# A change to a kernel

A Trainium2 kernel in raw Bass. Each change is traced through the code before it is run; then its result is given, and at the end why.

## The inputs

From the reference program:

~~~python
kernel_name = 'mk_gnn_resnorm_d2_gnn_r16_fe69d6'
_drawn_inputs = setup_inputs
def setup_inputs(seed: int=0):
    np.random.seed(seed)
    _w = jnp.asarray
    def _rec_inputs():
        import jax
        import jax.numpy as jnp
        _gk = jax.random.key(seed)
        x = -0.0004402 + 1 * jax.random.normal(jax.random.fold_in(_gk, 1), (6250, 16), jnp.float32)
        src = jax.random.randint(jax.random.fold_in(_gk, 2), (200000,), 0, 6250, jnp.int32)
        dst = jax.random.randint(jax.random.fold_in(_gk, 3), (200000,), 0, 6250, jnp.int32)
        _o = jnp.argsort(dst, stable=True)
        src = src[_o]
        dst = dst[_o]
        edge_attr_16 = -3.57403e-05 + 0.999761 * jax.random.normal(jax.random.fold_in(_gk, 12), (200000, 16), jnp.float32)
        return (x, src, dst, edge_attr_16)
    x, src, dst, edge_attr_16 = _rec_inputs()
    def _L0_gnn_setup():
        import jax, jax.numpy as jnp
        import numpy as np
        N_NODES = 1875
        N_EDGES = 18750
        IN_FEATS = 16
        OUT_FEATS = 16
        EDGE_DIM = 16
        key = jax.random.key(seed)
        ks = jax.random.split(key, 8)
        feat = jax.random.normal(ks[0], (N_NODES, IN_FEATS), dtype=jnp.float32)
        efeat = jax.random.normal(ks[1], (N_EDGES, EDGE_DIM), dtype=jnp.float32)
        W_msg = jax.random.normal(ks[2], (EDGE_DIM, IN_FEATS * OUT_FEATS), dtype=jnp.float32) * 0.1
        b_msg = jnp.zeros((IN_FEATS * OUT_FEATS,), dtype=jnp.float32)
        W_attn = jax.random.normal(ks[3], (EDGE_DIM, IN_FEATS * OUT_FEATS), dtype=jnp.float32) * 0.1
        b_attn = jnp.zeros((IN_FEATS * OUT_FEATS,), dtype=jnp.float32)
        src = jax.random.randint(ks[4], (N_EDGES,), 0, N_NODES, dtype=jnp.int32)
        dst = jax.random.randint(ks[5], (N_EDGES,), 0, N_NODES, dtype=jnp.int32)
        return {'feat': feat, 'efeat': efeat, 'W_msg': W_msg, 'b_msg': b_msg, 'W_attn': W_attn, 'b_attn': b_attn, 'src': src, 'dst': dst}
    _L0_gnn_all = _L0_gnn_setup()
    _L0_gnn_in = {k: v for k, v in _L0_gnn_all.items() if k in ('W_msg', 'b_msg', 'W_attn', 'b_attn')}
    del _L0_gnn_all
    def _L1_gnn_setup():
        import jax, jax.numpy as jnp
        import numpy as np
        N_NODES = 6250
        N_EDGES = 200000
        D_FEAT = 16
        key = jax.random.key(seed)
        k1, k2, k3 = jax.random.split(key, 3)
        x = jax.random.normal(k1, (N_NODES, D_FEAT), dtype=jnp.float32)
        edge_index = jax.random.randint(k2, (2, N_EDGES), 0, N_NODES, dtype=jnp.int64)
        edge_attr = jax.random.normal(k3, (N_EDGES, D_FEAT), dtype=jnp.float32)
        return {'x': x, 'edge_index': edge_index, 'edge_attr': edge_attr}
    _L1_gnn_all = _L1_gnn_setup()
    _L1_gnn_in = {k: v for k, v in _L1_gnn_all.items() if k in ()}
    del _L1_gnn_all
    return {'x': x, 'src': src, 'dst': dst, 'edge_attr_16': edge_attr_16, 'L0_gnn_W_msg': _L0_gnn_in['W_msg'], 'L0_gnn_b_msg': _L0_gnn_in['b_msg'], 'L0_gnn_W_attn': _L0_gnn_in['W_attn'], 'L0_gnn_b_attn': _L0_gnn_in['b_attn']}
def setup_inputs(seed=0):
    import zlib
    import numpy as np
    out = dict(_drawn_inputs(seed))
    spreads = {'L0_gnn_b_msg': (0.0, 0.1), 'L0_gnn_b_attn': (0.0, 0.1)}
    factors = {}
    for name, (base, spread) in spreads.items():
        noise = np.random.default_rng([zlib.crc32(name.encode()), seed]).standard_normal(out[name].shape)
        drawn = base * np.exp(spread * noise) if base else spread * noise
        out[name] = jnp.asarray(drawn.astype(out[name].dtype))
    for name, factor in factors.items():
        out[name] = (out[name] * factor).astype(out[name].dtype)
    return out
~~~

## The kernel

This version passes the check below. Parts that the changes do not touch are left out, as marked.

~~~python
import concourse.bass as bass
from concourse import mybir
from contextlib import ExitStack
import math
N = 6250
E = 200000
L = 8
NC = 49
NP = 128 * NC
EB = 512
NB = 391
EC = 1563
EP = 128 * EC
CH = 32
NQ = 49
NT = 239
NS = NT
ARENA = 47824
RC = 240
NR = 128 * RC
RW = 64
DW = 640
MW = 640
ZROW = NR + RC
K = 100
BIG = -1.0e35
NONE = 100000.0
PADS = -1.0e25
LOW = -3.0e38
WIDE = 880.0
NQE = 4
def plan(upto):
    done, t = [-5, -1], 0
    while len(done) < NQ:
        if upto(t + 1) >= min(CH * (len(done) + 1), EC):
            done.append(t)
        else:
            t += 1
    cover = [max(q for q in range(NQ) if done[q] + 5 <= t) for t in range(RC)]
    return upto, {t: q for q, t in enumerate(done)}, cover
FULL = plan(lambda t: min(EC, 64 + 8 * t))
RCAPS = [56, 45, 43, 41, 40, 40, 39, 38, 38, 37, 37, 36, 36, 35, 35, 35, 34, 34, 34, 33, 33, 33, 32, 32, 32, 32, 31, 31, 31,
         30, 30, 30, 30, 29, 29, 29, 28, 28, 28, 27, 27, 26, 26, 25, 25, 24, 23, 22]
RANKS = [1, 2, 3, 4, 5, 0] + list(range(6, NC - 1))
CAPS = [38] + [RCAPS[x] for x in RANKS]
CAND = 8
RK1 = NC - 1
MAIN = NC - 13
REST = NC - MAIN
BATCH = [(0, REST - 4), (REST - 4, REST - 2), (REST - 2, REST)]
DEG = [c + c % 2 for c in CAPS]
BINS = 64
LOB, HB = 21, 26
NBT = NB + 5
FAKE = 32 * (NP - N)
HALF = [0] + [12 + math.ceil(5.5 * math.sqrt(32 * c)) for c in range(1, NC + 1)]
WLO = max(h - 32 * c for c, h in enumerate(HALF))
CUTC = [1, CAND + 1, 28, NC + 1]
RUNLO = [WLO + 32 * c - HALF[c] for c in CUTC[0:3]]
RUNHI = [WLO + 32 * (c - 1) + HALF[c - 1] for c in CUTC[1:4]]
PART = [sum(c >= x for x in CUTC[1:3]) for c in range(NC + 1)]
BY_ACT = [c for c in range(1, NC + 1) if c % 5 in (2, 4)]
BY_DVE = [c for c in range(1, NC + 1) if c not in BY_ACT]
def sizes(d):
    return min((s for s in ([8] * e + [6] * f for e in range(9) for f in range(4)) if sum(s) == d), key=len)
GRP, FIRST, LAST = [], [], []
for k in range(NC):
    FIRST.append(len(GRP))
    for a, n in enumerate(sizes(DEG[k])):
        GRP.append((k, sum(sizes(DEG[k])[:a]), n, a))
    LAST.append(len(GRP) - 1)
NGR = len(GRP)
PAIR, FROM = [], []
for g in range(NGR):
    FROM.append(len(PAIR))
    PAIR += [(g, 2 * x) for x in range(GRP[g][2] // 2)]
FROM.append(len(PAIR))
RING = 64
AT, OLD, at, held = [], [], 0, []
for g in range(NGR):
    n = GRP[g][2]
    if at + n > RING:
        at = 0
    over = [h for h, lo, m in held if lo < at + n and at < lo + m]
    held = [(h, lo, m) for h, lo, m in held if h not in over] + [(g, at, n)]
    AT.append(at)
    OLD.append(max(over) if over else None)
    at += n
STEPS, MADE, USED, p, c = [], {}, {}, 0, 0
while c < NGR:
    i = len(STEPS)
    cons = c if MADE.get(LAST[GRP[c][0]], i) < i else None
    spare = cons is not None and p < NGR and i % 12 == 6 and c + 1 < NGR and p > LAST[GRP[c + 1][0]]
    prod = p if not spare and p < NGR and (OLD[p] is None or USED.get(OLD[p], i) <= i - 2) else None
    STEPS.append((prod, cons))
    if prod is not None:
        MADE[p] = i
        p += 1
    if cons is not None:
        USED[c] = i
        c += 1
CUTS = [(0, 16), (16, 32), (32, RK1)]
FR = 112
FAT, FOLD, at, held = [], [], 0, []
for g in range(NGR):
    k, n = GRP[g][0], GRP[g][2]
    if at + n > FR:
        at = 0
    over = [h for h, lo, m in held if lo < at + n and at < lo + m] + [LAST[k - 4]] * (k >= 4)
    held = [(h, lo, m) for h, lo, m in held if h not in over] + [(g, at, n)]
    FAT.append(at)
    FOLD.append(max(over) if over else None)
    at += n
SEGS = [[g] for g in range(LAST[0] + 1)]
for g in range(LAST[0] + 1, NGR):
    if GRP[g][0] < NC - 1 and g > FIRST[GRP[g][0]] and FAT[g] > FAT[g - 1]:
        SEGS[-1].append(g)
    else:
        SEGS.append([g])
HMS = [x + 1 for x, seg in enumerate(SEGS) for g in seg]
FINS = {USED[LAST[k]]: k for k in range(NC)}
NST = len(STEPS) + 4
NORMS = [p for p, c in STEPS].index(FIRST[MAIN + 4] + 2)
ADDS = [c for p, c in STEPS[-8:] if p is None]
def KEPT(n):
    return (n + 1) // 2
def gnn_kernel(nc, xt, dst, src, ea, eat, es, wc, cst, cst2, out):
    f32, bf16, i32 = mybir.dt.float32, mybir.dt.bfloat16, mybir.dt.int32
    ALU, ACT, AX = mybir.AluOpType, mybir.ActivationFunctionType, mybir.AxisListType
    RECD = nc.dram_tensor("rec_d", [EP, RW], i32, kind="Internal").ap()
    RTD = nc.dram_tensor("rt_d", [NR, 4], f32, kind="Internal").ap()
    NIDD = nc.dram_tensor("nid_d", [NR + 2], f32, kind="Internal").ap()
    E0D = nc.dram_tensor("e0_d", [NR], f32, kind="Internal").ap()
    CND = nc.dram_tensor("cn_d", [NR], f32, kind="Internal").ap()
    MKD = nc.dram_tensor("mk_d", [RC, MW], f32, kind="Internal").ap()
    FLD = nc.dram_tensor("fl_d", [2, RC], f32, kind="Internal").ap()
    FLGD = nc.dram_tensor("flg_d", [RC, L * 128], bf16, kind="Internal").ap()
    YD = nc.dram_tensor("y_d", [NP, 32], f32, kind="Internal").ap()
    DTD = nc.dram_tensor("dt_d", [ZROW + 1, DW], f32, kind="Internal").ap()
    ctx = ExitStack()
    with ctx:
# ... lines 142 to 189 left out
        SRC0 = prep([128, CAPS[0]], i32)
        KEY, KT, HOT = (prep([128, CAND]) for _ in range(3))
        KM, EC0 = (prep([128, 1]) for _ in range(2))
        RK = prep([128, RK1])
        WV = prep([1, 4])
        QE = EC // NQE + 1
        XLO = 16 * FR + 17 * max(DEG[0::3])
# ... lines 197 to 288 left out
        SCR = [EMF[:, 4096 + QW * i:4096 + QW * i + QW] for i in range(16)]
# ... lines 290 to 300 left out
        HGF = reg([128, 16 * FR])
# ... lines 302 to 304 left out
        XE = reg([128, 17 * sum(xtop)], i32)
# ... lines 306 to 349 left out
        names = """d_cs d_f d_w d_w2 d_sr d_i0 d_ini d_sc0 d_rl d_s1 d_tl d_mkd d_out d_xn d_fl d_fg d_lr d_fx
            v_hm v_ev v_x1 v_x3 v_tot v_id v_hist v_perm v_tab v_low v_M v_sa v_ln v_p v_pc v_q v_blk v_q0 v_e0 v_c a_c d_b0 d_wr d_c2 v_srch v_rr v_tr v_rb v_w v_gi
            v_mult v_tree v_rmax v_scan v_gm v_sub v_ex v_fx v_e v_var v_fin
            p_f p_o p_x p_y p_t p_T p_W p_mT p_S p_MB p_sum p_lr p_fx p_hist p_perm p_g
            a_w a_T a_exp a_mc a_dn a_z a_u a_r a_m a_ex a_fx
            g_m g_b d_sc d_x a_sq p_sq p_c p_v v_nrm a_x a_p a_out d_y d_yl d_yz v_xm d_xg v_ys d_ou v_ad""".split()
        S = {n: sem(n) for n in names}
        d_xi = [sem(f"d_xi{i}") for i in range(2)]
        d_hg = [sem(f"d_hg{i}") for i in range(2)]
        d_ro = [sem(f"d_ro{i}") for i in range(2)]
        d_bl = [sem(f"d_bl{i}") for i in range(8)]
        d_rec = [sem(f"d_rec{i}") for i in range(4)]
        d_mk = [sem(f"d_mk{i}") for i in range(3)]
        d_lt = [sem(f"d_lt{i}") for i in range(3)]
        d_st = [sem(f"d_st{i}") for i in range(4)]
        d_dt = [sem(f"d_dt{i}") for i in range(2)]
        d_xe = [sem(f"d_xe{i}") for i in range(3)]
        d_ea = [sem(f"d_ea{i}") for i in range(2)]
        d_h0 = [sem(f"d_h0_{a}") for a in range(LAST[0] + 1)]
        d_hl = [sem(f"d_hl{a}") for a in range(LAST[NC - 1] - FIRST[NC - 1] + 1)]
        d_h = [sem(f"d_h{i}") for i in range(4)]
        d_wr = [S["d_wr"], sem("d_wa"), sem("d_wb")]
        def runs(step, finish):
            for t in range(NT + 1):
                step(t, NT, FULL)
            finish(NT)
        def fork(eng, regular, general):
            over = eng.alloc_register(f"over_{eng.engine.value}")
            eng.wait_ge(S["v_tot"], 1)
            eng.reg_load(over, TOT[0:1, 0:1])
            with eng.If_lt(over, 1):
                regular()
            with eng.Else():
                general()
        def hg_sem(g):
            k, j0, n, a = GRP[g]
            return d_h0[a] if k == 0 else d_hl[a] if k == NC - 1 else d_h[k % 4]
        def hg_count(g):
            k, j0, n, a = GRP[g]
            if k in (0, NC - 1):
                return 16 * min(n, CAPS[k] - j0)
            return 16 * sum(CAPS[x] for x in range(1, k + 1) if x % 4 == k % 4)
        def em(g, lo=0, hi=None):
            hi = GRP[g][2] if hi is None else hi
            return EMR[:, 512 * (AT[g] + lo):512 * (AT[g] + hi)]
        def feat(g, lo=0, hi=None):
            k, j0, n, a = GRP[g]
            hi = n if hi is None else hi
            return HGF[:, 16 * (FAT[g] + lo):16 * (FAT[g] + hi)]
        def edge(k):
            lo = xoff[k % 3]
            return XE[:, lo:lo + 17 * DEG[k]].bitcast(f32).rearrange("p (j w) -> p j w", w=17)[:, :, 1:17]
        def part(k, lo, hi):
            return XP[:, roff[k % 2]:roff[k % 2] + DEG[k], lo:hi]
        def upper(x):
            return x.bitcast(bf16)[:, :, 1::2]
        def twice(x):
            return x.unsqueeze(2).broadcast_to([128, x.shape[1], 2, 16])
        block = ctx.enter_context(nc.Block())
        @block.sync
        def _(sp):
            sp.dma_start(FI[:, :], dst.rearrange("(b e) -> e b", e=EB)[0:1, 1:1 + NB],
                         allow_slow_non_contiguous=True).then_inc(S["d_f"], 16)
            sp.dma_start(CS[:, :], cst).then_inc(S["d_cs"], 16)
            sp.dma_start(WF[:, :], wc).then_inc(S["d_w"], 16)
            sp.dma_start(XL[:, :], xt[0:N, :].rearrange("(p c) w -> p (c w)", p=125)).then_inc(S["d_x"], 16)
            sp.dma_start(CS2[:, :], cst2).then_inc(S["d_c2"], 16)
            def features(q):
                n = min(QE, EC - QE * q)
                sp.dma_start(EAL[:, q % 2, 0:16 * n], eat[:, 16 * QE * q:16 * QE * q + 16 * n])\
                  .then_inc(d_ea[q % 2], 16)
            sp.wait_ge(d_wr[0], 16)
            features(0)
            sp.wait_ge(S["g_m"], 9)
            sp.dma_start(YD.rearrange("(p c) w -> p c w", c=NC), OUTR[:, :, :]).then_inc(S["d_yz"], 16)
            sp.wait_ge(S["d_yz"], 16)
            features(1)
            sp.wait_ge(S["a_w"], 2)
            sp.wait_ge(S["v_w"], 2)
            sp.wait_ge(S["g_m"], 2)
            for k, part in enumerate((0, 0, 0, 1, 1, 2)):
                sp.dma_start(WS[16 * k:16 * k + 16, :], WH[0:16, part, :]).then_inc(S["d_w2"], 16)
            for k in range(3):
                sp.dma_start(WS[96 + k:97 + k, :], WH[16:17, k, :]).then_inc(S["d_w2"], 16)
            sp.dma_start(WS[99:100, :], FLW[:, :]).then_inc(S["d_w2"], 16)
            for q in range(2, NQE):
                sp.wait_ge(S["a_sq"], q + 1)
                features(q)
            def regular():
                sp.wait_ge(S["d_y"], 16 * MAIN)
                sp.dma_start(XNN, xt[0:NP, :].rearrange("(p c) k -> p c k", c=NC)).then_inc(S["d_xn"], 16)
                sp.dma_start(YN[:, :, :], YD.rearrange("(p c) w -> p c w", c=NC)).then_inc(S["d_yl"], 16)
                sp.wait_ge(S["v_ln"], 1)
                for p0, p1 in ((0, 112), (112, 127)):
                    sp.dma_start(out[p0 * NC:p1 * NC, :].rearrange("(p c) k -> p c k", c=NC), XNN[p0:p1, :, :])\
                      .then_inc(S["d_out"], 16)
                sp.dma_start(out[127 * NC:N, :].unsqueeze(0), XNN[127:128, 0:N - 127 * NC, :]).then_inc(S["d_out"], 16)
                sp.wait_ge(S["d_out"], 48)
                sp.wait_ge(S["d_ou"], 16 * REST)
            def general():
                sp.wait_ge(S["v_srch"], 1)
                sp.dma_start(SR[:, 0:CH * (NQ - 1)].rearrange("p (q c) -> p q c", c=CH),
                             src[0:4096 * (NQ - 1)].rearrange("(q p c) -> p q c", p=128, c=CH)).then_inc(S["d_sr"], 16)
                sp.dma_start(SR[:, CH * (NQ - 1):EC], src[4096 * (NQ - 1):EP].rearrange("(p c) -> p c", p=128))\
                  .then_inc(S["d_sr"], 16)
                def load(q):
                    o, n = chunks[q]
                    if q >= 2:
                        sp.wait_ge(d_ro[q % 2], 16 * (q // 2))
                    sp.dma_start(RB[:, q % 2, 0:n, 0:16], ea[o:o + 128 * n, :].rearrange("(p c) k -> p c k", p=128))\
                      .then_inc(d_xi[q % 2], 16)
# ... lines 461 to 528 left out
                ends = DTD[0:NR, :].rearrange("(h t r) w -> t h r w", h=2, r=128)
                for h in range(2):
                    for k in range(2):
                        sp.dma_start(FLR[:, h, k, :], ends[:, h, 127 * k, :]).then_inc(S["d_lr"], 16)
                sp.wait_ge(S["a_fx"], 1)
                sp.dma_start(DTD[NR:NR + RC, :].rearrange("(h t) w -> t h w", h=2), FXS[:, :, :]).then_inc(S["d_fx"], 16)
                sp.wait_ge(S["v_fin"], 1)
                sp.dma_start(out[0:127 * NC, :].rearrange("(p c) k -> p c k", c=NC), Y2[0:127, :, :]).then_inc(S["d_out"], 16)
                sp.dma_start(out[127 * NC:N, :].unsqueeze(0), Y2[127:128, 0:N - 127 * NC, :]).then_inc(S["d_out"], 16)
                sp.wait_ge(S["d_out"], 32)
            fork(sp, regular, general)
        @block.gpsimd
        def _(g):
            g.memset(FLW[:, :], 0.0).then_inc(S["g_m"], 1)
            g.wait_ge(S["g_m"], 1)
            flv = FLW[:, :].rearrange("p (i a o) -> p i a o", a=2, o=16)
            g.memset(flv[:, :, 0, :], PADS).then_inc(S["g_m"], 1)
            g.memset(ONES[:, :], 1.0).then_inc(S["g_m"], 1)
            g.memset(LASTP[:, 0:1], 0.0).then_inc(S["g_m"], 1)
            g.wait_ge(S["g_m"], 4)
            g.memset(LT[96:99, :, :], 1.0).then_inc(S["g_m"], 1)
            g.wait_ge(S["g_m"], 5)
            g.memset(HGF[:, :], 0.0).then_inc(S["g_m"], 1)
            g.memset(NRM[:, :], 0.0).then_inc(S["g_m"], 1)
            g.memset(RAW[:, :], 0.0).then_inc(S["g_m"], 1)
            g.memset(OUTR[:, :, :], 0.0).then_inc(S["g_m"], 1)
            dv = dst.rearrange("(b e) -> b e", e=EB)
            g.wait_ge(S["v_q0"], 1)
            g.indirect_dma_start(BK[:, :], None, dv, bass.IndirectOffsetOnAxis(ap=QI[:, 0:1], axis=0)).then_inc(S["d_b0"], 16)
            g.wait_ge(S["v_e0"], 1)
            def run_of(x):
                g.indirect_dma_start(WRUN[x][:, :], None, dst.unsqueeze(1), bass.IndirectOffsetOnAxis(ap=RI[:, x:x + 1], axis=0))\
                 .then_inc(d_wr[x], 16)
            run_of(0)
            run_of(1)
            g.wait_ge(S["v_e0"], 2)
            g.indirect_dma_start(SRC0[:, :], None, src.unsqueeze(1), bass.IndirectOffsetOnAxis(ap=R0[:, 0:1], axis=0)).then_inc(S["d_b0"], 16)
            run_of(2)
            g.wait_ge(S["g_m"], 6)
            def gather(k, h):
                j0, n = GRP[h][1:3]
                for j in range(j0, min(j0 + n, CAPS[k])):
                    at = xoff[k % 3] + 17 * j
                    node = SRC0[:, j:j + 1] if k == 0 else XE[:, at:at + 1]
                    g.indirect_dma_start(feat(h, j - j0, j - j0 + 1), None, xt,
                                         bass.IndirectOffsetOnAxis(ap=node, axis=0)).then_inc(hg_sem(h), 16)
            def edges_of(k, start):
                lo = xoff[k % 3]
                g.indirect_dma_start(XE[:, lo:lo + 17 * DEG[k]], None, es,
                                     bass.IndirectOffsetOnAxis(ap=start, axis=0)).then_inc(d_xe[k % 3], 16)
            g.wait_ge(S["d_b0"], 32)
            gather(0, 0)
            edges_of(0, R0[:, 0:1])
            for h in range(1, LAST[0] + 1):
                gather(0, h)
            g.wait_ge(S["v_tab"], 1)
            edges_of(1, E0I[:, 1:2])
            g.wait_ge(d_xe[1], 16)
            gather(1, FIRST[1])
            def regular():
                def runs_of(k):
                    if k >= 3:
                        g.wait_ge(S["v_x1"], k - 2)
                        g.wait_ge(S["v_sa"], k - 2)
                        g.wait_ge(S["a_p"], 4 * (k - 3) + 3)
                        for h in range(FIRST[k - 3], LAST[k - 3] + 1):
                            g.wait_ge(hg_sem(h), hg_count(h))
                    edges_of(k, E0I[:, k:k + 1])
                def feats(k):
                    g.wait_ge(d_xe[k % 3], 16 * (k // 3 + 1))
                    for h in range(FIRST[k] + (k == 1), LAST[k] + 1):
                        if FOLD[h] is not None:
                            g.wait_ge(S["v_mult"], FROM[FOLD[h] + 1])
                        if h == FIRST[k] + 1 and k + 1 < NC:
                            runs_of(k + 1)
                        gather(k, h)
                g.wait_ge(S["d_yz"], 16)
                def results(k):
                    g.wait_ge(S["a_out"], k + 1)
                    g.wait_ge(S["v_sa"], k + 1)
                    g.indirect_dma_start(YD, bass.IndirectOffsetOnAxis(ap=NODE[:, k:k + 1], axis=0), OUTR[:, k, :], None)\
                     .then_inc(S["d_y"], 16)
                for k in range(1, NC):
# ... lines 612 to 744 left out
        def _(a):
# ... lines 746 to 759 left out
            def counts(lo, hi):
                for x in range(lo, hi):
                    c = BY_ACT[x]
                    if x == 0 or PART[c] != PART[BY_ACT[x - 1]]:
                        a.wait_ge(d_wr[PART[c]], 16)
# ... lines 765 to 776 left out
            def regular():
                def evac(g):
                    n = GRP[g][2]
# ... lines 780 to 783 left out
                def sums(k):
                    a.wait_ge(S["p_g"], LAST[k] + 1)
# ... lines 786 to 791 left out
                def weights(g):
                    k, j0, n, x = GRP[g]
# ... lines 794 to 796 left out
                def first(k):
                    d = DEG[k]
                    a.wait_ge(S["v_ev"], k + 1)
                    if k >= 2:
                        a.wait_ge(S["p_T"], LAST[k - 2] + 1)
# ... lines 802 to 806 left out
                def second(k):
                    a.wait_ge(S["v_x1"], k + 1)
                    if k >= 2:
                        a.wait_ge(S["p_T"], LAST[k - 2] + 1)
# ... lines 811 to 817 left out
                for i in range(NST + 1):
                    p, c = STEPS[i] if i < len(STEPS) else (None, None)
                    for k in range(1, NC):
                        if p == FIRST[k] - 4:
                            first(k)
                        if p == FIRST[k] - 3:
# ... lines 824 to 826 left out
                    if c is not None:
                        x, w, shift = weights(c)
                        a.wait_ge(S["v_M"], GRP[c][0] + 1)
# ... lines 830 to 907 left out
                    if g >= 1:
                        a.wait_ge(S["a_r"], 2 * g)
                    a.activation(LN.rearrange("p (c i o) -> p c i o", i=16, o=16), d[:, :, 0, :, :], ACT.Ln)\
                     .then_inc(S["a_r"], 1)
                    a.wait_ge(S["a_r"], 2 * g + 1)
                    if g >= 1:
                        a.wait_ge(S["v_e"], 5 * (g - 1) + 3)
                    a.activation(RR, LN, ACT.Exp, scale=-1.0).then_inc(S["a_r"], 1)
                for k in range(2):
                    a.wait_ge(S["v_var"], k + 1)
                    a.activation(ST[:, 2, :], ST[:, 1, :], ACT.Sqrt).then_inc(S["a_z"], 1)
            fork(a, regular, general)
        @block.tensor
        def _(pe):
            pe.wait_ge(S["d_cs"], 16)
            pe.wait_ge(S["v_p"], 1)
            pe.matmul(PMB[:, 0:NB], ONE, FF[:, :], start=True, stop=True).then_inc(S["p_f"], 1)
            pe.wait_ge(S["g_m"], 7)
            pe.wait_ge(S["a_sq"], 1)
            pe.matmul(PDR, ONES[0:17, :], WSQ[:, :], start=True, stop=True).then_inc(S["p_c"], 1)
            pe.wait_ge(S["v_id"], 1)
            def check(q):
                n = min(QE, EC - QE * q)
                pe.wait_ge(S["a_sq"], q + 3)
                for w in range(16):
                    i = pe.matmul(PW[:, q, 0:n], IDB[:, :], SQ[:, q % 2, w, 0:n], start=(w == 0), stop=(w == 15))
                i.then_inc(S["p_sq"], 1)
            def perm(x):
                pe.wait_ge(S["v_perm"], x + 1)
                for c in range(*CUTS[x]):
                    i = pe.matmul(PDN[:, 0:2 * NC], OHQ[:, c, :], RH[:, c, :, :].rearrange("p v k -> p (v k)"),
                                  start=(c == 0), stop=(c == RK1 - 1))
                return i
            pe.wait_ge(S["v_hist"], 1)
            pe.matmul(PMB[:, 0:HB], TRI, CNTB[:, :], start=True, stop=True)
            pe.matmul(PMB[:, HB:2 * HB], ONES[:, :], CNTB[:, :], start=True, stop=True).then_inc(S["p_hist"], 1)
            check(0)
            pe.wait_ge(S["v_hist"], 2)
            check(1)
            check(2)
            perm(0)
            perm(1)
            perm(2).then_inc(S["p_perm"], 1)
            check(3)
            pe.wait_ge(S["v_nrm"], 1)
            for z in range(4):
                i = pe.matmul(PX[0:1, 2, 128 * z:128 * z + 128], NRM[:, 4 + z:5 + z], IDN, start=True, stop=True)
            i.then_inc(S["p_v"], 1)
            def regular():
                pe.wait_ge(S["v_xm"], 2)
                pe.wait_ge(S["g_m"], 9)
                pe.wait_ge(S["d_w2"], 160)
                pe.wait_ge(S["v_id"], 1)
                def T(g):
                    k, j0, n, a = GRP[g]
                    pe.wait_ge(S["v_x3"], k + 1)
                    pe.wait_ge(S["a_p"], 4 * k + 4)
                    if g >= 1:
                        pe.wait_ge(S["a_T"], g)
                    for j in range(n):
                        i = pe.transpose(PTB[0:K, 128 * j:128 * j + 128], part(k, 0, K)[:, j0 + j, :], IDB[:, :])
                    i.then_inc(S["p_T"], 1)
                def W(g, x):
                    s = FROM[g] + x
                    if x == 0:
                        pe.wait_ge(S["a_T"], g + 1)
                    if s >= 2:
                        pe.wait_ge(S["v_mult"], s - 1)
                    for j in range(2):
                        lo = 128 * (PAIR[s][1] + j)
                        i = pe.matmul(PAIRS[s % 2][:, j, :], LT[:, g % 3, lo:lo + 128], WS[:, :], start=True, stop=True)
                    i.then_inc(S["p_W"], 1)
                def gsum(g, lo, hi):
                    k, j0, n, a = GRP[g]
                    half = n // 2
                    if g in ADDS:
                        n = half + KEPT(half)
                    for j in range(lo, min(hi, n)):
                        if j == 0:
                            if a == 0 and k >= 1:
                                pe.wait_ge(S["a_dn"], k)
                            pe.wait_ge(S["a_exp"], g + 1)
# ... lines 990 to 996 left out
                        i = pe.matmul(PDR, IDN, x, start=(a == 0 and j == 0),
                                      stop=(g == LAST[k] and j == n - 1))
# ... lines 999 to 1004 left out
                for i in range(NST):
# ... lines 1006 to 1008 left out
                    ahead = [(p, x) for x in range(2, GRP[p][2] // 2)] if p is not None else []
# ... lines 1010 to 1017 left out
            def general():
# ... lines 1019 to 1109 left out
                for h in range(2):
                    for c in range(5):
                        of = (SCR[12], SCR[13], SCR[14])[c // 2]
                        at = (RC * (c % 2) if c < 4 else 0) + 120 * h
                        i = pe.transpose(PW[0:120, 2 * h + c // 4, 128 * (c % 4):128 * (c % 4) + 128], of[:, at:at + 120], IDN)
# ... lines 1115 to 1117 left out
        def _(v):
            chain = [0]
            lk = ctx.enter_context(nc.semaphore("v_link"))
            def link(i):
                chain[0] += 1
                i.then_inc(lk, 1)
                v.wait_ge(lk, chain[0])
            v.wait_ge(S["d_f"], 16)
            v.tensor_copy(FF[:, :], FI[:, :]).then_inc(S["v_p"], 1)
            v.wait_ge(S["d_cs"], 16)
            v.tensor_copy(IDB[:, :], IDN).then_inc(S["v_id"], 1)
            v.wait_ge(S["p_f"], 1)
            link(v.tensor_scalar(JK[:, 0:NB], PMB[:, 0:NB], NVAL[:, 0:1], None, ALU.is_lt, ALU.add, accum_out=BC[:, 0:1]))
            v.tensor_copy(QI[:, 0:1], BC[:, 0:1]).then_inc(S["v_q0"], 1)
            v.tensor_copy(FB[:, :], PMB[:, 0:NB])
            v.wait_ge(S["a_w"], 1)
            v.tensor_tensor(WD[:, :], WF[:, :], WH[:, 0, :], ALU.subtract).then_inc(S["v_w"], 1)
            v.wait_ge(S["d_b0"], 16)
            link(v.tensor_scalar(JK[:, :], BK[:, :], NVAL[:, 0:1], None, ALU.is_lt, ALU.add, accum_out=CB[:, 0:1]))
            link(v.scalar_tensor_tensor(E5[:, :], BC[:, 0:1], float(EB), CB[:, 0:1], ALU.mult, ALU.add))
            for x in range(3):
                i = v.tensor_scalar(RI[:, x:x + 1], E5[:, :], float(RUNLO[x] - WLO), None, ALU.add)
            i.then_inc(S["v_e0"], 1)
            v.wait_ge(S["a_w"], 2)
            v.tensor_tensor(WH[:, 2, :], WD[:, :], WH[:, 1, :], ALU.subtract).then_inc(S["v_w"], 1)
            def counts(part):
                v.wait_ge(d_wr[part], 16)
                for x, c in enumerate(BY_DVE):
                    if PART[c] == part:
                        if x >= 2:
                            v.wait_ge(S["v_c"], x - 1)
                        at = WLO + 32 * c - HALF[c] - RUNLO[part]
                        v.tensor_scalar((JK, JK2)[x % 2][:, 0:2 * HALF[c]], WRUN[part][:, at:at + 2 * HALF[c]], NVAL[:, c:c + 1], None,
                                        ALU.is_lt, ALU.add, accum_out=RAW[:, c:c + 1]).then_inc(S["v_c"], 1)
            v.wait_ge(S["d_c2"], 16)
            v.wait_ge(S["g_m"], 8)
            counts(0)
            v.wait_ge(S["v_c"], sum(c <= CAND for c in BY_DVE))
            v.wait_ge(S["a_c"], sum(c <= CAND for c in BY_ACT))
            M = CAND + 1
            link(v.tensor_tensor(RAT[:, 0:M], RAW[:, 0:M], SCL[:, 0:M], ALU.mult))
            link(v.scalar_tensor_tensor(SS[:, 0:M], RAT[:, 0:M], E5[:, 0:1], OFS[:, 0:M], ALU.add, ALU.add))
            link(v.tensor_tensor(DG[:, 0:CAND], SS[:, 1:M], SS[:, 0:CAND], ALU.subtract))
            link(v.scalar_tensor_tensor(KT[:, :], DG[:, 0:CAND], float(CAND), KO, ALU.mult, ALU.add))
            link(v.scalar_tensor_tensor(KEY[:, :], DG[:, 0:CAND], float(CAPS[0]), KT[:, :], ALU.is_le, ALU.mult))
            link(v.tensor_reduce(KM[:, :], KEY[:, :], AX.X, ALU.max))
            link(v.tensor_scalar(HOT[:, :], KEY[:, :], KM[:, 0:1], None, ALU.is_equal))
            def chosen(of, to):
                link(v.tensor_tensor(KT[:, :], HOT[:, :], of, ALU.mult))
                link(v.tensor_reduce(to, KT[:, :], AX.X, ALU.add))
            chosen(SS[:, 0:CAND], EC0[:, :])
            v.tensor_scalar(R0[:, :], EC0[:, :], float(E), None, ALU.min).then_inc(S["v_e0"], 1)
            chosen(DG[:, 0:CAND], SELD[:, :])
            chosen(NVAL[:, 0:CAND], SELN[:, :])
            v.wait_ge(S["p_c"], 1)
            v.tensor_reduce(WID[:, 2:3], PX[0:1, 2, :], AX.X, ALU.max)
            v.wait_ge(S["a_sq"], 2)
            link(v.tensor_reduce(NRM[0:125, 5:6], XL[:, :], AX.X, ALU.max))
            C1 = CAND - 1
            def swapped(of, to):
                link(v.scalar_tensor_tensor(KT[:, 1:CAND], of[:, 1:CAND], of[:, 0:1], HOT[:, 1:CAND], ALU.subtract, ALU.mult))
                link(v.tensor_tensor(to, of[:, 1:CAND], KT[:, 1:CAND], ALU.subtract))
            swapped(SS, FE1[:, 0:C1])
            swapped(NVAL, PK[:, 0:C1])
            swapped(DG, KEY[:, 0:C1])
            link(v.tensor_scalar(DGC[:, 0:C1], KEY[:, 0:C1], float(LOB), float(LOB + HB - 1), ALU.max, ALU.min))
            link(v.tensor_scalar(KEY[:, 0:C1], KEY[:, 0:C1], 63.0, None, ALU.min))
            link(v.scalar_tensor_tensor(PK[:, 0:C1], PK[:, 0:C1], 64.0, KEY[:, 0:C1], ALU.mult, ALU.add))
            counts(1)
            counts(2)
            v.wait_ge(S["v_c"], len(BY_DVE))
            v.wait_ge(S["a_c"], len(BY_ACT))
            link(v.tensor_tensor(RAT[:, :], RAW[:, :], SCL, ALU.mult))
            link(v.scalar_tensor_tensor(SS[:, :], RAT[:, :], E5[:, 0:1], OFS, ALU.add, ALU.add))
            link(v.tensor_tensor(DG[:, :], SS[:, 1:50], SS[:, 0:49], ALU.subtract))
            link(v.tensor_scalar(DGC[:, C1:RK1], DG[:, CAND:NC], float(LOB), float(LOB + HB - 1), ALU.max, ALU.min))
            link(v.tensor_tensor(OH, DGC[:, :].unsqueeze(1).broadcast_to([128, HB, RK1]),
                                 IOTA[:, LOB:LOB + HB].unsqueeze(2).broadcast_to([128, HB, RK1]), ALU.is_equal))
            ohf, cumf = (x.rearrange("p b c -> p (b c)") for x in (OH, CUM))
            link(v.tensor_tensor_scan(cumf, ohf, LASTP[:, 0:1].broadcast_to([128, HB * RK1]), 0.0, ALU.add, ALU.max))
            link(v.tensor_copy(LASTP[:, 1:HB + 1], CUM[:, :, RK1 - 1]))
            v.tensor_tensor(CNTB[:, :], LASTP[:, 1:HB + 1], LASTP[:, 0:HB], ALU.subtract).then_inc(S["v_hist"], 1)
            link(v.scalar_tensor_tensor(RAT[:, :], RAT[:, :], 2.0, KKC, ALU.mult, ALU.add))
            link(v.tensor_tensor(RAT[:, :], RAT[:, :], RAT[:, :], ALU.mult))
            link(v.tensor_tensor(RAT[:, :], RAT[:, :], WWC, ALU.is_ge))
            link(v.tensor_reduce(NRM[:, 6:7], RAT[:, :], AX.X, ALU.max))
            link(v.tensor_scalar(JK[:, NC:NC + 1], KM[:, :], 0.5, None, ALU.is_lt))
            link(v.tensor_scalar(JK[:, 0:NC], DG[:, :], float(RCAPS[0]), None, ALU.is_gt))
            link(v.tensor_reduce(NRM[:, 7:8], JK[:, 0:NC + 1], AX.X, ALU.max))
            link(v.tensor_scalar(JK[:, 128:128 + NC - CAND], DG[:, CAND:NC], 63.0, None, ALU.min))
            link(v.scalar_tensor_tensor(PK[:, C1:RK1], NVAL[:, CAND:NC], 64.0, JK[:, 128:128 + NC - CAND], ALU.mult, ALU.add))
            v.wait_ge(S["p_hist"], 1)
            total = PMB[:, HB:2 * HB]
            base = JK[:, 256:256 + HB]
            link(v.tensor_copy(JK[:, 0:HB], total))
            link(v.tensor_tensor_scan(SUF[:, :][:, ::-1], JK[:, 0:HB][:, ::-1], JK[:, 0:HB][:, ::-1], 0.0, ALU.add, ALU.max))
            link(v.tensor_tensor(base, SUF[:, :], total, ALU.subtract))
            link(v.scalar_tensor_tensor(base, base, -1.0, LASTP[:, 0:HB], ALU.add, ALU.subtract))
            link(v.tensor_tensor(BASE, base, PMB[:, 0:HB], ALU.add))
            link(v.tensor_tensor(CUM, CUM, BASE.unsqueeze(2).broadcast_to([128, HB, RK1]), ALU.add))
            link(v.tensor_tensor(CUM, CUM, OH, ALU.mult))
            v.tensor_reduce(RK[:, :], CUM.rearrange("p b c -> p c b"), AX.X, ALU.add).then_inc(S["v_hist"], 1)
            v.wait_ge(S["v_hist"], 2)
            link(v.tensor_copy(FE1[:, C1:RK1], SS[:, CAND:NC]))
            link(v.tensor_copy(KI[:, :], RK[:, :]))
            link(v.tensor_scalar(KI[:, :], KI[:, :], 7, None, ALU.logical_shift_right))
            link(v.tensor_copy(KF[:, :], KI[:, :]))
            link(v.scalar_tensor_tensor(QFR[:, :], KF[:, :], -128.0, RK[:, :], ALU.mult, ALU.add))
            def onehot(c0, c1):
                m = c1 - c0
                v.tensor_tensor(OHQ[:, c0:c1, :], QFR[:, c0:c1].unsqueeze(2).broadcast_to([128, m, 128]),
                                IOTA.unsqueeze(1).broadcast_to([128, m, 128]), ALU.is_equal)
                link(v.tensor_tensor(OHK[:, c0:c1, :], KF[:, c0:c1].unsqueeze(2).broadcast_to([128, m, NC]),
                                     RPOS.unsqueeze(1).broadcast_to([128, m, NC]), ALU.is_equal))
                for x, val in enumerate((PK, FE1)):
                    i = v.tensor_tensor(RH[:, c0:c1, x, :], OHK[:, c0:c1, :],
                                        val[:, c0:c1].unsqueeze(2).broadcast_to([128, m, NC]), ALU.mult)
                i.then_inc(S["v_perm"], 1)
            onehot(*CUTS[0])
            onehot(*CUTS[1])
            onehot(*CUTS[2])
            for q in range(NQE):
                if q == NQE - 1:
                    v.wait_ge(S["p_perm"], 1)
                    v.tensor_scalar(E0I[:, :], PDN[:, NC:2 * NC], float(E + FAKE), None, ALU.min).then_inc(S["v_tab"], 1)
                v.wait_ge(S["p_sq"], q + 1)
                i = v.tensor_reduce(NRM[:, q:q + 1], PW[:, q, 0:min(QE, EC - QE * q)], AX.X, ALU.max)
            link(i)
            v.tensor_reduce(NRM[:, 4:5], NRM[:, 0:NQE], AX.X, ALU.max).then_inc(S["v_nrm"], 1)
            link(v.tensor_tensor(JK[:, 128:128 + HB], SUF[:, :], CAPB, ALU.is_gt))
            link(v.tensor_reduce(VIO[:, :], JK[:, 128:128 + HB], AX.X, ALU.add))
            v.wait_ge(S["p_v"], 1)
            link(v.tensor_reduce(WV[:, :], PX[0:1, 2, :].rearrange("p (x q) -> p x q", x=4), AX.X, ALU.max))
            link(v.tensor_scalar(WID[:, 1:2], WV[:, 1:2], 1.0, WID[:, 2:3], ALU.max, ALU.mult))
            link(v.scalar_tensor_tensor(WID[:, 3:4], WV[:, 0:1], 1.0, WID[:, 1:2], ALU.add, ALU.mult))
            link(v.scalar_tensor_tensor(VIO[0:1, :], WID[:, 3:4], WIDE, VIO[0:1, :], ALU.is_gt, ALU.add))
            link(v.tensor_tensor(VIO[0:1, :], VIO[0:1, :], WV[:, 2:3], ALU.add))
            v.tensor_tensor(TOT[:, :], VIO[0:1, :], WV[:, 3:4], ALU.add).then_inc(S["v_tot"], 1)
            common = chain[0]
            def regular():
                v.memset(XP[:, :, 96:99], 1.0).then_inc(S["v_xm"], 1)
                v.memset(XP[:, 0:roff[1] + 1:roff[1], 99], 0.0).then_inc(S["v_xm"], 1)
                link(v.tensor_copy(PKI, PDN[:, 0:NC]))
                link(v.tensor_scalar(DGI, PKI, 63, None, ALU.bitwise_and))
                link(v.tensor_copy(DEGR, DGI))
                link(v.tensor_copy(DEGR[:, 0:1], SELD[:, :]))
                link(v.tensor_scalar(NODE, PKI, 6, None, ALU.logical_shift_right))
                link(v.tensor_copy(NODE[:, 0:1], SELN[:, :]))
                v.tensor_scalar(POS, DEGR, 0.0, None, ALU.is_gt)
                def valid(k):
                    d = DEG[k]
                    if k >= 2:
                        v.wait_ge(S["v_hm"], HMS[LAST[k - 2]])
                    if k >= 1:
                        v.wait_ge(S["a_p"], 4 * (k - 1) + 1)
                    link(v.tensor_scalar(VLD[:, 0:d], IOTA[:, 0:d], DEGR[:, k:k + 1], None, ALU.is_lt))
                    link(v.tensor_scalar(FLR2[:, k % 2, 0:d], VLD[:, 0:d], LOW, 1.0, ALU.mult, ALU.add))
                    v.wait_ge(d_xe[k % 3], 16 * (k // 3 + 1))
                    v.tensor_tensor(edge(k), edge(k), VLD[:, 0:d].unsqueeze(2).broadcast_to([128, d, 16]), ALU.mult)\
                     .then_inc(S["v_ev"], 1)
                def diff(k):
                    v.wait_ge(S["v_ev"], k + 1)
# ... lines 1280 to 1282 left out
                def low(k):
                    v.wait_ge(S["v_x1"], k + 1)
                    if k >= 2:
                        v.wait_ge(S["p_T"], LAST[k - 2] + 1)
                    x = RM[:, 0:DEG[k], :]
                    v.tensor_tensor(part(k, 32, 48), x, upper(x), ALU.subtract).then_inc(S["v_x3"], 1)
                def floors(lo, hi):
                    k, j0 = GRP[lo][0:2]
                    for g in range(lo, hi):
                        v.wait_ge(hg_sem(g), hg_count(g))
                    if lo == FIRST[k]:
                        v.wait_ge(S["v_ev"], k + 1)
                    n = sum(GRP[g][2] for g in range(lo, hi))
# ... lines 1296 to 1298 left out
                def mult(s):
                    g, j = PAIR[s]
                    k = GRP[g][0]
# ... lines 1302 to 1308 left out
                    x = s - FROM[FIRST[k]]
                    v.tensor_tensor_reduce(em(g, j, j + 2).rearrange("p (x c) -> p x c", c=32), w, hb, 1.0, LOW, ALU.mult, ALU.max,
                                           accum_out=MXC[:, k % 2, x:x + 1]).then_inc(S["v_mult"], 1)
                def collapse(k):
                    n = FROM[LAST[k] + 1] - FROM[FIRST[k]]
                    v.wait_ge(S["v_mult"], FROM[LAST[k] + 1])
                    link(v.tensor_reduce(CM[:, 0, k:k + 1], MXC[:, k % 2, 0:n], AX.X, ALU.max))
                    v.tensor_scalar(CM[:, 1, k:k + 1], CM[:, 0, k:k + 1], -1.0, None, ALU.mult).then_inc(S["v_M"], 1)
                def gm(g, h):
                    w = 8 * GRP[g][2]
# ... lines 1319 to 1321 left out
                def pairs(g):
                    half = GRP[g][2] // 2
# ... lines 1324 to 1418 left out
                for i in range(NST):
                    p, c = STEPS[i] if i < len(STEPS) else (None, None)
                    nx = STEPS[i + 1][0] if i + 1 < len(STEPS) else None
                    ahead = [FROM[p] + x for x in range(GRP[p][2] // 2)] if p is not None else []
# ... lines 1423 to 1428 left out
                    if p is not None and p == LAST[GRP[p][0]]:
                        collapse(GRP[p][0])
# ... lines 1431 to 1434 left out
                    if nx is not None:
                        k = GRP[nx][0]
                        if k in (0, NC - 1):
                            floors(nx, nx + 1)
                        elif nx == FIRST[k]:
                            for seg in SEGS:
                                if GRP[seg[0]][0] == k:
                                    floors(seg[0], seg[-1] + 1)
                    if p is not None:
                        for k in range(1, NC):
                            if p == max(FIRST[k] - 6, 0):
                                valid(k)
                            if p == FIRST[k] - 5:
                                diff(k)
                            if p == FIRST[k] - 4:
                                low(k)
                            if p == FIRST[k] - 3:
# ... lines 1452 to 1459 left out
            def general():
# ... lines 1461 to 1463 left out
                for h in range(LAST[0] + 1):
                    v.wait_ge(hg_sem(h), hg_count(h))
                v.wait_ge(hg_sem(FIRST[1]), 16 * GRP[FIRST[1]][2])
# ... lines 1467 to 1510 left out
                link(v.tensor_scalar(T1[:, :], NRW[:, :], 0.0, NONE, ALU.is_equal, ALU.mult))
# ... lines 1512 to 1524 left out
                link(v.tensor_scalar(G2[:, :], DG[:, :], 0.0, None, ALU.is_equal))
# ... lines 1526 to 1563 left out
                v.tensor_tensor(FLT[:, :, 0:1], TN[:, :, 1:2], TN[:, :, 0:1], ALU.is_equal).then_inc(S["v_tr"], 1)
                v.tensor_tensor(FLT[:, :, 1:2], TN[:, :, 128:129], TN[:, :, 1:2], ALU.is_equal).then_inc(S["v_tr"], 1)
# ... lines 1566 to 1735 left out
def kernel(**inputs):
# ... lines 1737 to 1743 left out
    eat = np.concatenate([eap.reshape(128, EC, 16)[:, lo:lo + EC // NQE + 1].transpose(0, 2, 1).reshape(128, -1)
                          for lo in range(0, EC, EC // NQE + 1)], 1)
# ... lines 1746 to 1764 left out
    cst[:, 820:884] = [128 * sum(c >= d for c in RCAPS) for d in range(BINS)]
# ... lines 1766 to 1779 left out
    for name, a in (("xt", xt), ("dst", dstp), ("src", srcp), ("ea", eap), ("eat", eat), ("es", es), ("wc", wc), ("cst", cst), ("cst2", cst2)):
        a = np.ascontiguousarray(a)
        arrays[f"in_{name}"] = a
        args.append(nc.dram_tensor(f"in_{name}", a.shape, mybir.dt.from_np(a.dtype), kind="ExternalInput").ap())
# ... lines 1784 to 1787 left out
~~~

## The check

Each version is built for the chip and then run in the instruction-level simulator with its race detector on. The run must end, and the outputs must be finite and agree with the reference within bounds. A version can fail by a data race, a semaphore race, a deadlock, NaN or inf, wrong values, a read of memory that it has not written, or a refusal by the build. The simulator fills memory that was never written with NaN and refuses most reads of bytes that still belong to an earlier tile.

## Change 1, to the kernel above

~~~diff
--- before.py
+++ after.py
@@ -47,6 +47,7 @@
 RK1 = NC - 1
 MAIN = NC - 13
 REST = NC - MAIN
+FLIGHT = 3
 BATCH = [(0, REST - 4), (REST - 4, REST - 2), (REST - 2, REST)]
 DEG = [c + c % 2 for c in CAPS]
 BINS = 64
@@ -389,6 +390,11 @@
             if k in (0, NC - 1):
                 return 16 * min(n, CAPS[k] - j0)
             return 16 * sum(CAPS[x] for x in range(1, k + 1) if x % 4 == k % 4)
+        def landed(k, j):
+            h = next(h for h in range(FIRST[k], LAST[k] + 1) if GRP[h][1] <= j < GRP[h][1] + GRP[h][2])
+            if k in (0, NC - 1):
+                return hg_sem(h), 16 * (j - GRP[h][1] + 1)
+            return hg_sem(h), 16 * (sum(CAPS[x] for x in range(1, k) if x % 4 == k % 4) + j + 1)
         def em(g, lo=0, hi=None):
             hi = GRP[g][2] if hi is None else hi
             return EMR[:, 512 * (AT[g] + lo):512 * (AT[g] + hi)]
@@ -565,11 +571,15 @@
             g.indirect_dma_start(SRC0[:, :], None, src.unsqueeze(1), bass.IndirectOffsetOnAxis(ap=R0[:, 0:1], axis=0)).then_inc(S["d_b0"], 16)
             run_of(2)
             g.wait_ge(S["g_m"], 6)
+            sent = []
             def gather(k, h):
                 j0, n = GRP[h][1:3]
                 for j in range(j0, min(j0 + n, CAPS[k])):
                     at = xoff[k % 3] + 17 * j
                     node = SRC0[:, j:j + 1] if k == 0 else XE[:, at:at + 1]
+                    if len(sent) >= FLIGHT:
+                        g.wait_ge(*landed(*sent[-FLIGHT]))
+                    sent.append((k, j))
                     g.indirect_dma_start(feat(h, j - j0, j - j0 + 1), None, xt,
                                          bass.IndirectOffsetOnAxis(ap=node, axis=0)).then_inc(hg_sem(h), 16)
             def edges_of(k, start):
~~~

### Trace

1. The hunks, in order.
   - `FLIGHT = 3` is a new module constant.
   - `landed(k, j)` is a new helper that returns the semaphore of the group holding column j of slot k, and a threshold.
   - In `gather`, `sent = []` records issued gathers. Before each gather from the fourth on, `g.wait_ge(*landed(*sent[-FLIGHT]))` is issued on the gpsimd queue.
   - Semaphores touched: `d_h0[a]`, `d_hl[a]`, `d_h[k % 4]`, now with a new waiter. No buffer, shape or PSUM bank changes.

2. Names and scope. `landed` is defined beside `hg_count`, ahead of `block`, and `FLIGHT` is global. `landed` uses `FIRST`, `LAST`, `GRP` and `CAPS`, all built at module level. In `next(h for h in ...)`, groups of slot k are contiguous in j and cover DEG[k] >= CAPS[k], so a match always exists. The new instruction is a plain queue wait, the same form as `g.wait_ge(S["g_m"], 6)`. Legal.

3. Are the thresholds reachable? Slot 0 has CAPS[0] = 38 and sizes 8,8,8,8,6, so groups 0 to 4. For (0,0), `d_h0[0]` >= 16; for (0,8), `d_h0[1]` >= 16; for (0,37), `d_h0[4]` >= 96, and six gathers give 96. Slot 1 has CAPS 45, DEG 46, groups 5 to 10; (1,44) gives `d_h[1]` >= 720, equal to `hg_count`. Slot 5 starts at 16 * (45 + 1) = 736. Slot 48 has CAPS 22, sizes 8,8,6; (48,21) gives `d_hl[2]` >= 96. The counts agree with what is issued.

4. Can the new waits hang? Each one waits on a gather issued three earlier on the same queue. That gather's own waits precede it, and its completion needs nothing later on the queue. For example, the first gather of slot 2 waits on (1,42), threshold 16 * 43 = 688 on `d_h[1]`, already issued. No cycle arises from these waits.

5. What can meet the waits? First trips, group 0: (0,0), (0,1) and (0,2) are issued with no wait, each with `.then_inc(hg_sem(h), 16)` on `d_h0[0]`. Before (0,3) comes `wait_ge(d_h0[0], 16)`. Three DMAs are in flight, able to post up to 48 on one semaphore. Is 16 tied to (0,0)? The Trainium skill's page on DMA says that a DMA's participating engines finish independently and post +1 each, and that with two DMAs in flight sharing one semaphore a lower threshold can pass before the earlier one has fully landed. So 16 may be made up of increments from (0,1) and (0,2), or a mix.

6. Does any line order those three? They are adjacent on the gpsimd queue with no wait between. The same skill page says that two DMAs through one queue are not ordered at completion; the completion semaphore is the only ordering. Nothing closes the question for (0,3). The next trip, (0,4), waits for 32 with (0,1), (0,2), (0,3) possibly in flight: the same defect.

7. A middle trip: slot 5, j = 10 waits for (5,7), 16 * (45 + 8) = 848 on `d_h[1]`, while (5,8) and (5,9) also increment `d_h[1]`. Again different increments can meet it. At the start of a group of slot 0, say (0,8), the wait for (0,5) is 96 on `d_h0[0]`, with (0,6) and (0,7) on that same semaphore. At the last trip, (48,21) waits for (48,18), 48 on `d_hl[2]`, with (48,19) and (48,20) outstanding.

8. Were the existing waits on these semaphores of this kind? `hg_count` is a full total per group for slots 0 and 48 and a cumulative total otherwise. `FOLD` includes `LAST[k - 4]`, so `g.wait_ge(S["v_mult"], FROM[FOLD[h] + 1])` holds slot k's gathers until slot k-4 has been consumed. Thus at those waits every increment issued is required. Most of the new waits are partial and lack that property.

9. Is data harmed? Consumers still wait through `floors` on full totals, and the feature ring still waits on `v_mult`. An early pass of the throttle merely lets a fourth gather start, as the former code did. Values and memory order stay as before. Whether `general` calls `gather` lies in lines left out.

10. Weighing. No data race, hang or wrong value follows from the change. The ambiguous partial waits occur from the fourth gather, on the common path, on every schedule. A semaphore race at `wait_ge(d_h0[0], 16)` is the expected first report.

Verdict before the run: it fails with a semaphore race (chance of passing: 8 in 100).

### Result

The version failed with a semaphore race.

~~~text
SemaphoreRace: Pool (I-2798) waits for semaphore $241 d_h0_0 >= 16, which can be met by Pool (I-2789) (incremented it to 16) and also by Pool (I-2795) (incremented it to 48): on hardware the wait may pass after either.
~~~

## Trying a fix

Steps 5 and 6 found it: I-2789 and I-2795 match two of the first three gathers on `d_h0_0`, and the wait I-2798 at 16 names neither. Step 7's partial waits share the slip. One repair is to wait only for everything issued on a semaphore, at most `FLIGHT` gathers at a time.

~~~diff
--- before.py
+++ after.py
@@ -578,6 +578,7 @@
                     at = xoff[k % 3] + 17 * j
                     node = SRC0[:, j:j + 1] if k == 0 else XE[:, at:at + 1]
-                    if len(sent) >= FLIGHT:
-                        g.wait_ge(*landed(*sent[-FLIGHT]))
+                    if sent and len(sent) % FLIGHT == 0:
+                        for s, n_done in {id(landed(*x)[0]): landed(*x) for x in sent[-FLIGHT:]}.values():
+                            g.wait_ge(s, n_done)
                     sent.append((k, j))
                     g.indirect_dma_start(feat(h, j - j0, j - j0 + 1), None, xt,
~~~

Each batch of three now drains before the next begins. The dictionary keeps the highest threshold per semaphore, so the first wait is 48 on `d_h0[0]`, and a batch that crosses groups with different semaphores waits on both semaphores. Every threshold equals all that was issued on its semaphore, and later increments follow the wait on the Pool queue. The main risk is a left-out user of these semaphores or changed timing. No wait needs later Pool work, so passing is likely. Chance of passing: 90 in 100.

The patched version passed the check.

The run confirms that waiting for all that was issued closes the race at `d_h0_0` and in the later batches; the patched version was not run on a chip. The patch cures the fault and keeps the limit of three gathers in flight. It gives up the sliding window: a batch drains before the next starts, so two younger gathers no longer overlap a new one. The message's counts place I-2789 and I-2795: each gather adds 16, so the increments to 16 and to 48 are those of the first and the third gather on `d_h0[0]`.

## Why change 1 failed

A wait for at least a count identifies a transfer only if no uncounted increment can help to meet it. An uncounted one is safe when ordered after the wait or after the counted increments. The younger gathers were ordered after neither. The Trainium skill's page on DMA gives the ground: each engine posts its own increment, and DMAs in flight on one semaphore can together fill a lower count.

Only the checker objects, by the printed code. The wait was pure pacing. Index reads are guarded by `d_b0` and `d_xe`, reuse of feature columns by `v_mult`, and readers in `floors` wait for `hg_count` totals. An early pass merely starts a gather sooner, so that more than three can be in flight.

The trace in hindsight. The forecast was right. Step 5 decided it, and step 6 ruled out an order from the shared queue. Recounted: the group sizes of slot 0 and the thresholds in steps 3, 4 and 7 hold. The failing run stopped at `d_h0_0`, so it does not test the later places in step 7 or the absence of a hang in step 4. The patched version passed with full-count waits in place of the partial ones, which shows that its own waits do not hang but does not test the sliding ones. Step 9 left open whether `general` calls `gather`, which rests on left-out lines and does not affect the finding.

To carry over. When a change throttles DMAs by waiting on a running count, check how many DMAs may be in flight on that semaphore: a threshold below the total issued identifies no particular transfer unless the uncounted increments are ordered after the wait or after the counted ones, and sharing one queue does not give that order.
